# A change to a kernel

A Trainium2 kernel in Tile for eight cores. Each change is traced through the code before it is run; then its result is given, and at the end why.

## The inputs

From the reference program:

~~~python
kernel_name = 'mk_sandwich_d1_jaxref_r4_0b5ec1'
~~~

The reference program's inputs, by name, type and shape, before any split over the cores:

~~~text
L0_attn_inputs: bfloat16 [4, 1024, 256]
L0_attn_ln1_scale: bfloat16 [256]
L0_attn_ln1_bias: bfloat16 [256]
L0_attn_wq: bfloat16 [256, 16, 16]
L0_attn_wk: bfloat16 [256, 16, 16]
L0_attn_wv: bfloat16 [256, 16, 16]
L0_attn_wo: bfloat16 [16, 16, 256]
L0_attn_ln2_scale: bfloat16 [256]
L0_attn_ln2_bias: bfloat16 [256]
L0_attn_w1: bfloat16 [256, 1024]
L0_attn_b1: bfloat16 [1024]
L0_attn_w2: bfloat16 [1024, 256]
L0_attn_b2: bfloat16 [256]
L0_ffn_gate_w: bfloat16 [256, 8]
L0_ffn_sh_gate: bfloat16 [256, 512]
L0_ffn_sh_up: bfloat16 [256, 512]
L0_ffn_sh_down: bfloat16 [512, 256]
L0_ffn_rt_gate: bfloat16 [8, 256, 512]
L0_ffn_rt_up: bfloat16 [8, 256, 512]
L0_ffn_rt_down: bfloat16 [8, 512, 256]
~~~

## The kernel

This version passes the check below. Parts that the changes do not touch are left out, as marked.

~~~python
import concourse.bass as bass
import concourse.tile as tile
from concourse import mybir
from concourse.libnrt import PhysicalAddress, get_dma_mask_from_physical, logical_to_physical_core_id
F32 = mybir.dt.float32
BF = mybir.dt.bfloat16
I32 = mybir.dt.int32
ALU = mybir.AluOpType
ACTF = mybir.ActivationFunctionType
AX = mybir.AxisListType
I16 = mybir.dt.int16
POOL = mybir.EngineType.Pool
PE = mybir.EngineType.PE
ACT = mybir.EngineType.Activation
DVE = mybir.EngineType.DVE
CAP = 128
GROUPS = [list(range(8))]
def input_shard_spec():
    return {"L0_attn_inputs": (("core_a", "core_b"), "hbm", None)}
def _peers(arm):
    base = arm.logical - arm.logical % 8
    me = arm.logical % 8
    phys = [logical_to_physical_core_id(base + r, arm.node_id_4, trn_type="TRN2") for r in range(8)]
    return me, phys
def kernel(tc, ins, outs):
    nc = tc.nc
    out = outs[0]
    V, S, G, T, SP = nc.vector, nc.scalar, nc.gpsimd, nc.tensor, nc.sync
# ... lines 29 to 35 left out
    ):
        def bank(dt=F32, shape=None, name="mm"):
            return ps.tile(shape or [128, 512], dt, tag="mm", name=name)
        x = sb.tile([128, 4, 256], BF, name="x")
        xin = i["attn_inputs"][:, :, :].rearrange("o (b p) d -> p (o b) d", p=128)
        SP.dma_start(out=x[:, 0:2, :], in_=xin[:, 0:2, :])
        S.dma_start(out=x[:, 2:4, :], in_=xin[:, 2:4, :])
        wks = wts.tile([128, 2, 256], BF, name="wks")
        SP.dma_start(out=wks[:], in_=i["attn_wk"][:, :, :].rearrange("(k p) h m -> p k (h m)", p=128))
        lnp = cst.tile([128, 4, 2], BF, name="lnp")
        for n, nm in enumerate(["attn_ln1_scale", "attn_ln1_bias", "attn_ln2_scale", "attn_ln2_bias"]):
            SP.dma_start(out=lnp[:, n, :], in_=i[nm][:].rearrange("(k p) -> p k", p=128))
        wvs = wts.tile([128, 2, 256], BF, name="wvs")
        SP.dma_start(out=wvs[:], in_=i["attn_wv"][:, :, :].rearrange("(k p) h m -> p k (h m)", p=128))
        wqs = wts.tile([128, 2, 256], BF, name="wqs")
        SP.dma_start(out=wqs[:], in_=i["attn_wq"][:, :, :].rearrange("(k p) h m -> p k (h m)", p=128))
        wos = wts.tile([128, 2, 256], BF, name="wos")
        SP.dma_start(out=wos[:], in_=i["attn_wo"][:, :, :].rearrange("(g h) m d -> (h m) g d", g=2))
        b1b = cst.tile([128, 8], BF, name="b1b")
        SP.dma_start(out=b1b[:], in_=i["attn_b1"][:].rearrange("(k p) -> p k", p=128))
        b2r = cst.tile([1, 256], BF, name="b2r")
        SP.dma_start(out=b2r[:], in_=i["attn_b2"][:].rearrange("(o d) -> o d", o=1))
        w1s = wts.tile([128, 2, 1024], BF, name="w1s")
        SP.dma_start(out=w1s[:], in_=i["attn_w1"][:, :].rearrange("(k p) n -> p k n", p=128))
        w2s = wts.tile([128, 8, 256], BF, name="w2s")
        SP.dma_start(out=w2s[:], in_=i["attn_w2"][:, :].rearrange("(k p) n -> p k n", p=128))
        gws = wts.tile([128, 2, 8], BF, name="gws")
        SP.dma_start(out=gws[:], in_=i["ffn_gate_w"][:, :].rearrange("(k p) n -> p k n", p=128))
        shg = wts.tile([128, 2, 512], BF, name="shg")
        SP.dma_start(out=shg[:], in_=i["ffn_sh_gate"][:, :].rearrange("(k p) n -> p k n", p=128))
        shu = wts.tile([128, 2, 512], BF, name="shu")
        SP.dma_start(out=shu[:], in_=i["ffn_sh_up"][:, :].rearrange("(k p) n -> p k n", p=128))
        shd = wts.tile([128, 4, 256], BF, name="shd")
        SP.dma_start(out=shd[:], in_=i["ffn_sh_down"][:, :].rearrange("(k p) n -> p k n", p=128))
        rg, ru, rd = [], [], []
        for e in range(8):
            t = wts.tile([128, 2, 512], BF, name=f"rg{e}")
            SP.dma_start(out=t[:], in_=i["ffn_rt_gate"][e, :, :].rearrange("(k p) n -> p k n", p=128))
            rg.append(t)
            t = wts.tile([128, 2, 512], BF, name=f"ru{e}")
            SP.dma_start(out=t[:], in_=i["ffn_rt_up"][e, :, :].rearrange("(k p) n -> p k n", p=128))
            ru.append(t)
            t = wts.tile([128, 4, 256], BF, name=f"rd{e}")
            SP.dma_start(out=t[:], in_=i["ffn_rt_down"][e, :, :].rearrange("(k p) n -> p k n", p=128))
            rd.append(t)
        def ones(shape, name, dt=BF):
            t = cst.tile(shape, dt, name=name)
            G.memset(t[:], 1.0)
            return t
        def sel(ap, pattern, base, cm, op=ALU.is_ge, fill=0.0):
            G.affine_select(out=ap, in_=ap, pattern=pattern, compare_op=op, fill=fill, base=base, channel_multiplier=cm)
        wz = cst.tile([128, 512], BF, name="wz")
        V.memset(wz[:].bitcast(F32), 0.0)
        epst = cst.tile([128, 2], F32, name="epst")
        V.memset(epst[:, 0:1], 1e-5)
        V.memset(epst[:, 1:2], 1e-6)
        eps11 = cst.tile([128, 1], F32, name="eps11")
        V.memset(eps11[:], 1e-11)
        scr = cst.tile([1, 4], F32, name="scr")
        E5, E6 = epst[:, 0:1], epst[:, 1:2]
        ident = ones([128, 128], "ident")
# ... lines 97 to 100 left out
        par = cst.tile([128, 2], F32, name="par")
        mask32 = cst.tile([128, 2, 16], BF, name="mask32")
        mask128 = bd16[:].rearrange("p a b -> p (a b)")
        inc = ones([128, 512], "inc")
# ... lines 105 to 108 left out
        vbd = sb.tile([128, 8, 8, 2, 16], BF, name="vbd")
        G.memset(vbd[:].rearrange("p a b c d -> p (a b c d)").bitcast(F32), 0.0)
        zst = sb.tile([128, 34], F32, name="zst")
        G.memset(zst[:], 0.0)
        lnf = cst.tile([128, 4, 2], F32, name="lnf")
        pre = sb.tile([128, 34], F32, name="pre")
        gath = [sb.tile([128, 8, 256], BF, name=f"gath{b}") for b in range(4)]
        def stats_a(srcs, epsap, nm, scale=1.0):
            n = len(srcs)
            st = sb.tile([128, n, 6], F32, name=nm + "st")
            mv = sb.tile([128, n, 2], F32, name=nm + "mv")
            sd = sb.tile([128, n], F32, name=nm + "sd")
            for b in range(n):
                V.bn_stats(out=st[:, b, :], in_=srcs[b])
            for b in range(n):
                V.bn_aggr(out=mv[:, b, :], in_=st[:, b, :])
            S.activation(out=sd[:], in_=mv[:, :, 1], func=ACTF.Sqrt, bias=epsap, scale=scale)
            return mv, sd
        def stats_b(mv, sd, nm, neg=True):
            n = sd.shape[1]
            rs = sb.tile([128, n], F32, name=nm + "rs")
            V.reciprocal(out=rs[:], in_=sd[:])
            nm_ = None
            if neg:
                nm_ = sb.tile([128, n], F32, name=nm + "nm")
                V.scalar_tensor_tensor(out=nm_[:], in0=mv[:, :, 0], scalar=-1.0, in1=rs[:], op0=ALU.mult, op1=ALU.mult)
            return rs, nm_
        def prefetch(func, after):
            S.activation(out=scr[:, 0:1], in_=after, func=func, scale=0.0)
        def norm_act(dst, src, rs, nm_, b):
            S.activation(out=dst, in_=src, func=ACTF.Identity, scale=rs[:, b : b + 1], bias=nm_[:, b : b + 1])
        def norm_dve(dst, src, mv, rs, b):
            V.tensor_scalar(out=dst, in0=src, scalar1=mv[:, b, 0:1], scalar2=rs[:, b : b + 1], op0=ALU.subtract, op1=ALU.mult)
        def transpose_half(dst, src, h, scale, bias):
            pt = bank(BF, [128, 2, 256], name="tp")
            for k in range(2):
                for b in range(2):
                    T.transpose(pt[:, k, b * 128 : (b + 1) * 128], src[:, 2 * h + b, k * 128 : (k + 1) * 128], ident[:])
            hs_ = slice(h * 256, h * 256 + 256)
            V.tensor_scalar(out=dst[:, 0, hs_], in0=pt[:, 0, :], scalar1=scale[:, 0:1], scalar2=bias[:, 0:1], op0=ALU.mult, op1=ALU.add)
            S.activation(out=dst[:, 1, hs_], in_=pt[:, 1, :], func=ACTF.Identity, scale=scale[:, 1:2], bias=bias[:, 1:2])
        n1 = sb.tile([128, 4, 256], BF, name="n1")
        x0 = sb.tile([128, 4, 256], F32, name="x0", tag="f4", bufs=2)
        x0h = sb.tile([128, 4, 256], BF, name="x0h")
        x0l = sb.tile([128, 4, 256], BF, name="x0l")
        xT = sb.tile([128, 2, 512], BF, name="xT")
        phk = sb.tile([128, 4, 256], BF, name="phk")
        vt = sb.tile([128, 4, 256], BF, name="vt")
        Sb = sb.tile([128, 2, 8, 2, 16], BF, name="Sb")
        mine = sb.tile([128, 34], F32, name="mine")
        mineS = mine[:, 0:32].bitcast(BF).rearrange("p (g d) -> p g d", g=2)
        qT = sb.tile([128, 2, 512], BF, name="qT")
        kE = sb.tile([128, 2, 8, 2, 64], BF, name="kE")
        aT = sb.tile([128, 2, 512], BF, name="aT")
        pq = sb.tile([128, 2, 512], BF, name="pq")
        EPS = 0.001
        attn_order = tc.manual_schedule(engines={PE, ACT, DVE})
        attn_order.__enter__()
        def keep_warm(n):
            p = bank(name="warm")
            for _ in range(n):
                T.matmul(p[:], wz[:, 0:128], wz[:], start=True, stop=True)
        prefetch(ACTF.Sqrt, wz[0:1, 0:1])
        keep_warm(10)
        s0 = [stats_a([x[:, 2 * h + b, :] for b in range(2)], eps11[:], f"l1{h}", scale=1.0 + 1e-6) for h in range(2)]
# ... lines 174 to 178 left out
        V.tensor_copy(out=lnf[:], in_=lnp[:])
        sd0 = []
        for h in range(2):
            sd = sb.tile([128, 2], F32, name=f"l0sd{h}")
# ... lines 183 to 196 left out
        V.tensor_copy(out=mask32[:], in_=par[:].unsqueeze(2).to_broadcast([128, 2, 16]))
        for g in range(2):
            p = bank()
            for k in range(2):
                T.matmul(p[:], wqs[:, k, g * 128 : (g + 1) * 128], xT[:, k, :], start=k == 0, stop=k == 1)
            S.activation(out=qT[:, g, :], in_=p[:], func=ACTF.Relu)
            V.tensor_scalar(out=qT[:, g, :], in0=qT[:, g, :], scalar1=EPS, scalar2=None, op0=ALU.add)
        for h in range(2):
            mv = s0[h][0]
            r0 = sb.tile([128, 2], F32, name=f"l0rs{h}")
            V.reciprocal(out=r0[:], in_=sd0[h][:])
            for b in range(2):
                norm_dve(x0[:, 2 * h + b, :], x[:, 2 * h + b, :], mv, r0, b)
            G.tensor_copy(out=x0h[:, 2 * h : 2 * h + 2, :], in_=x0[:, 2 * h : 2 * h + 2, :])
            G.tensor_tensor(out=x0l[:, 2 * h : 2 * h + 2, :], in0=x0[:, 2 * h : 2 * h + 2, :], in1=x0h[:, 2 * h : 2 * h + 2, :], op=ALU.subtract)
        for g in range(2):
            pt = bank(BF, [128, 512], name="tp")
            for b in range(4):
                T.transpose(pt[:, b * 128 : (b + 1) * 128], phk[:, b, g * 128 : (g + 1) * 128], ident[:])
            for q in range(2):
                S.activation(out=kE[:, g, :, q, :], in_=pt[:].rearrange("p (c t) -> p c t", t=64), func=ACTF.Copy, scale=par[:, q : q + 1])
        for g in range(2):
            p = bank(name="cum")
            for b in range(4):
                T.matmul(p[:, b * 128 : 512], phk[:, b, g * 128 : g * 128 + 128], inc[:, 0 : 512 - b * 128], start=b == 0, stop=b == 3, skip_group_check=True)
            V.tensor_copy(out=mine[:, 32 + g : 33 + g], in_=p[:, 511:512])
            V.tensor_tensor(out=pq[:, g, :], in0=p[:], in1=qT[:, g, :], op=ALU.mult)
        for g in range(2):
            p = bank(name="st")
            pc = p[:, 0:256].rearrange("p (c d) -> p c d", d=32)
            for b in range(4):
                for c0, c1, rows in ((2 * b + 1, 8, 128), (2 * b, 2 * b + 1, 64)):
                    for j in range(4):
                        fs = slice(g * 128 + 32 * j, g * 128 + 32 * j + 32)
                        T.matmul(pc[32 * j : 32 * j + 32, c0:c1, :], phk[0:rows, b, fs], vt[0:rows, b, fs].unsqueeze(1).to_broadcast([rows, c1 - c0, 32]),
                                 start=b == 0 and rows == 128, stop=b == 3, skip_group_check=True)
# ... lines 233 to 244 left out
        for cc_ in range(2):
# ... lines 246 to 254 left out
        acc = [pa.tile([128, 512], F32, name=f"num{g}", tag=f"acc{g}") for g in range(2)]
        cm = causal[:].unsqueeze(1).to_broadcast([128, 8, 64])
        def scores(g):
            scs = [bank(name="sc") for _ in range(4)]
            for c in range(8):
                for j in range(4):
                    pr = slice(32 * j, 32 * j + 32)
                    T.matmul(scs[j][:, c * 64 : c * 64 + 64], kE[pr, g, c, :, :].rearrange("p q t -> p (q t)"), qT[pr, g, c * 64 : c * 64 + 64], start=True, stop=True)
            return scs
        def inter(g):
            for c in range(1, 8):
                for j in range(4):
                    pr = slice(32 * j, 32 * j + 32)
                    T.matmul(acc[g][pr, c * 64 : c * 64 + 64], Sb[pr, g, c - 1, :, :].rearrange("p q d -> p (q d)"), qT[pr, g, c * 64 : c * 64 + 64], start=c == 1, stop=False, skip_group_check=True)
        def masked(g, scs):
            A = [sb.tile([128, 8, 64], BF, name=f"A{g}{j}") for j in range(4)]
            raw = {}
            for j in (2, 3):
                raw[j] = sb.tile([128, 8, 64], BF, name=f"Ar{g}{j}")
                S.copy(out=raw[j][:], in_=scs[j][:].rearrange("p (c t) -> p c t", t=64))
            for j in (0, 1):
                V.tensor_tensor(out=A[j][:], in0=scs[j][:].rearrange("p (c t) -> p c t", t=64), in1=cm, op=ALU.mult)
            return A, raw
        def masked2(A, raw):
            for j in (2, 3):
                V.tensor_tensor(out=A[j][:], in0=raw[j][:], in1=cm, op=ALU.mult)
        def av(g, A):
            for c in range(8):
                for j in range(4):
                    T.matmul(acc[g][32 * j : 32 * j + 32, c * 64 : c * 64 + 64], vbd[:, c, g * 4 + j, :, :].rearrange("p q d -> p (q d)"), A[j][:, c, :], start=False, stop=False, skip_group_check=True)
        def prefix(g):
            for j in range(4):
                pr = slice(32 * j, 32 * j + 32)
                T.matmul(acc[g][pr, :], preS[pr, g, :], qT[pr, g, :], start=False, stop=True, skip_group_check=True)
            V.tensor_tensor(out=aT[:, g, :], in0=acc[g][:], in1=rden[g][:], op=ALU.mult)
# ... lines 290 to 293 left out
        bk = sb.tile([128, 2, 8], BF, name="bk")
        for g in range(2):
            V.tensor_scalar(out=bk[:, g, :], in0=bd16[:, :, 0], scalar1=pre[:, 32 + g : 33 + g], scalar2=None, op0=ALU.mult)
        den = bank(name="den")
# ... lines 298 to 303 left out
        rt = sb.tile([128, 8, 8], BF, name="rt")
# ... lines 305 to 308 left out
        rr16 = sb.tile([128, 8, 8, 16], BF, name="rr16")
        G.tensor_copy(out=rr16[:], in_=rt[:].unsqueeze(3).to_broadcast([128, 8, 8, 16]))
        av(0, A0)
        x2p = [bank(name="x2p") for h in range(2)]
        def x0_add(h):
            for b in range(2):
                o = x2p[h][:, b * 256 : b * 256 + 256]
                T.matmul(o, ident[:], x0h[:, 2 * h + b, :], start=b == 0, stop=False, skip_group_check=True)
                T.matmul(o, ident[:], x0l[:, 2 * h + b, :], start=False, stop=False, skip_group_check=True)
        x0_add(0)
        rden = []
        for g in range(2):
# ... lines 321 to 323 left out
            t = sb.tile([128, 512], F32, name=f"rden{g}")
# ... lines 325 to 331 left out
        identf = cst.tile([128, 128], F32, name="identf")
        G.tensor_copy(out=identf[:], in_=ident[:])
        ones128 = ones([128, 128], "ones128")
        tri = cst.tile([128, 128], BF, name="tri")
        G.tensor_tensor(out=tri[:], in0=inc[:, 0:128], in1=ident[:], op=ALU.subtract)
        iof = cst.tile([128, 1024], I16, name="iof")
        G.iota(iof[:], pattern=[[1, 1024]], base=0, channel_multiplier=0)
        iop = cst.tile([128, 8], F32, name="iop")
        G.iota(iop[:], pattern=[[128, 8]], base=0, channel_multiplier=1, allow_small_or_imprecise_dtypes=True)
        dwn = cst.tile([128, 8], F32, name="dwn")
        G.iota(dwn[:], pattern=[[-1, 8]], base=8, channel_multiplier=0, allow_small_or_imprecise_dtypes=True)
        e128 = cst.tile([128, 8], F32, name="e128")
        G.iota(e128[:], pattern=[[128, 8]], base=0, channel_multiplier=0, allow_small_or_imprecise_dtypes=True)
        b1f = cst.tile([128, 8], F32, name="b1f")
        G.tensor_copy(out=b1f[:], in_=b1b[:])
        x2 = sb.tile([128, 4, 256], F32, name="x2", tag="f4", bufs=2)
        x2h = sb.tile([128, 4, 256], BF, name="x2h")
        x2l = sb.tile([128, 4, 256], BF, name="x2l")
        n2 = sb.tile([128, 4, 256], BF, name="n2")
        yT = sb.tile([128, 2, 512], BF, name="yT")
        for h in range(2):
            for g in range(2):
                for b in range(2):
                    o = x2p[h][:, b * 256 : b * 256 + 256]
                    T.matmul(o, aT[:, g, (2 * h + b) * 128 : (2 * h + b + 1) * 128], wos[:, g, :], start=False, stop=g == 1, skip_group_check=True)
        def half(p, b):
            return p[:, b * 256 : b * 256 + 256]
        s2 = [stats_a([half(x2p[h], b) for b in range(2)], E6, f"l2{h}") for h in range(2)]
        for h in range(2):
            p, (mv, sd) = x2p[h], s2[h]
            rs, nm_ = stats_b(mv, sd, f"l2{h}", neg=h == 0)
            if h == 0:
                norm_act(n2[:, 0, :], half(p, 0), rs, nm_, 0)
            else:
                prefetch(ACTF.Gelu_apprx_tanh, sd[0:1, 0:1])
                norm_dve(n2[:, 2, :], half(p, 0), mv, rs, 0)
            norm_dve(n2[:, 2 * h + 1, :], half(p, 1), mv, rs, 1)
# ... lines 369 to 376 left out
        hid = sb.tile([128, 8, 512], BF, name="hid", tag="big")
# ... lines 378 to 383 left out
        x4 = sb.tile([128, 4, 256], F32, name="x4")
        n3 = sb.tile([128, 4, 256], F32, name="n3", tag="f4", bufs=2)
        hf = sb.tile([128, 4, 256], F32, name="hf", tag="f4", bufs=2)
        hh = sb.tile([128, 4, 256], BF, name="hh")
        hT = sb.tile([128, 2, 512], BF, name="hT")
        lT = sb.tile([128, 2, 512], BF, name="lT")
        x3p = [bank(name="x3p") for h in range(2)]
# ... lines 391 to 400 left out
        def x4_of(h, rs, nm_):
            for b in range(2):
                norm_act(n3[:, 2 * h + b, :], half(x3p[h], b), rs, nm_, b)
                V.tensor_tensor(out=x4[:, 2 * h + b, :], in0=n3[:, 2 * h + b, :], in1=x[:, 2 * h + b, :], op=ALU.add)
            return stats_a([x4[:, 2 * h + b, :] for b in range(2)], E5, f"l4{h}")
        def h_of(h, mv, sd):
            rs, _ = stats_b(mv, sd, f"l4{h}", neg=False)
            for b in range(2):
                norm_dve(hf[:, 2 * h + b, :], x4[:, 2 * h + b, :], mv, rs, b)
            G.tensor_copy(out=hh[:, 2 * h : 2 * h + 2, :], in_=hf[:, 2 * h : 2 * h + 2, :])
            pt = bank(F32, [128, 2, 256], name="ht")
            for b in range(2):
                for k in range(2):
                    T.transpose(pt[:, k, b * 128 : (b + 1) * 128], hf[:, 2 * h + b, k * 128 : (k + 1) * 128], identf[:])
            return pt
        def hT_of(h, pt):
            S.copy(out=hT[:, :, h * 256 : h * 256 + 256], in_=pt[:])
            V.tensor_tensor(out=lT[:, :, h * 256 : h * 256 + 256], in0=pt[:], in1=hT[:, :, h * 256 : h * 256 + 256], op=ALU.subtract)
        s3 = [stats_a([half(x3p[0], b) for b in range(2)], E5, "l30")]
        rs, nm_ = stats_b(*s3[0], "l30")
        s4 = [x4_of(0, rs, nm_)]
        s3.append(stats_a([half(x3p[1], b) for b in range(2)], E5, "l31"))
        keep_warm(9)
        pt0 = h_of(0, *s4[0])
        rs, nm_ = stats_b(*s3[1], "l31")
        s4.append(x4_of(1, rs, nm_))
        hT_of(0, pt0)
        prefetch(ACTF.Silu, s4[1][1][0:1, 0:1])
        keep_warm(6)
        pt1 = h_of(1, *s4[1])
        keep_warm(4)
        hT_of(1, pt1)
        attn_order.__exit__(None, None, None)
        route_order = tc.manual_schedule(engines={PE, ACT})
        route_order.__enter__()
        ffn = [pa.tile([128, 512], F32, name=f"ffn{n}", tag=f"acc{n}") for n in range(2)]
        def fo(b):
            return ffn[b // 2][:, (b % 2) * 256 : (b % 2) * 256 + 256]
        hs = sb.tile([128, 4, 512], BF, name="hs")
        def shared(m):
            pg, pu = bank(name="pg"), bank(name="pu")
            for w, p in ((shg, pg), (shu, pu)):
                for k in range(2):
                    T.matmul(p[:], w[:, k, m * 128 : (m + 1) * 128], hT[:, k, :], start=k == 0, stop=k == 1)
            sg = sb.tile([128, 512], BF, name="sg", bufs=2)
            S.activation(out=sg[:], in_=pg[:], func=ACTF.Silu)
            V.tensor_tensor(out=hs[:, m, :], in0=pu[:], in1=sg[:], op=ALU.mult)
# ... lines 448 to 452 left out
        mx = sb.tile([128, 4], F32, name="mx")
        V.tensor_reduce(out=mx[:], in_=lg3, axis=AX.X, op=ALU.max)
        eq = sb.tile([128, 4, 8], F32, name="eq")
        V.tensor_tensor(out=eq[:], in0=lg3, in1=mx[:].unsqueeze(2).to_broadcast([128, 4, 8]), op=ALU.is_equal)
        V.tensor_tensor(out=eq[:], in0=eq[:], in1=dwn[:].unsqueeze(1).to_broadcast([128, 4, 8]), op=ALU.mult)
        wm = sb.tile([128, 4], F32, name="wm")
        V.tensor_reduce(out=wm[:], in_=eq[:], axis=AX.X, op=ALU.max)
        oh = sb.tile([128, 4, 8], BF, name="oh")
        V.tensor_tensor(out=oh[:], in0=eq[:], in1=wm[:].unsqueeze(2).to_broadcast([128, 4, 8]), op=ALU.is_equal)
        sc = sb.tile([128, 4], F32, name="sc")
        S.activation(out=sc[:], in_=mx[:], func=ACTF.Tanh, scale=0.5)
        V.tensor_scalar(out=sc[:], in0=sc[:], scalar1=1.0, scalar2=0.5, op0=ALU.add, op1=ALU.mult)
        shared(0)
        rk = bank(name="rk")
        T.matmul(rk[:, 0:32], tri[:], oh[:].rearrange("p b e -> p (b e)"), start=True, stop=False, skip_group_check=True)
        for b in range(3):
            for b2 in range(b + 1, 4):
                T.matmul(rk[:, b2 * 8 : b2 * 8 + 8], ones128[:], oh[:, b, :], start=False, stop=(b == 2), skip_group_check=True)
        for b in range(4):
            T.matmul(rk[:, 32:40], ones128[:], oh[:, b, :], start=False, stop=b == 3, skip_group_check=True)
        rk3 = rk[:, 0:32].rearrange("p (b e) -> p b e", e=8)
        t2 = sb.tile([128, 4, 8], F32, name="t2")
        V.tensor_scalar(out=t2[:], in0=rk3, scalar1=CAP, scalar2=4096.0, op0=ALU.is_ge, op1=ALU.mult)
        V.tensor_tensor(out=t2[:], in0=t2[:], in1=e128[:].unsqueeze(1).to_broadcast([128, 4, 8]), op=ALU.add)
        u = sb.tile([128, 4, 2, 8], F32, name="u")
        V.tensor_tensor(out=u[:, :, 0, :], in0=rk3, in1=oh[:], op=ALU.mult)
        V.tensor_tensor(out=u[:, :, 1, :], in0=t2[:], in1=oh[:], op=ALU.mult)
        ps2 = sb.tile([128, 4, 2], F32, name="ps2")
        V.tensor_reduce(out=ps2[:], in_=u[:], axis=AX.X, op=ALU.add)
        pos = sb.tile([128, 4], F32, name="pos")
        V.tensor_tensor(out=pos[:], in0=ps2[:, :, 0], in1=ps2[:, :, 1], op=ALU.add)
        pb = sb.tile([128, 4, 2], BF, name="pb")
        V.tensor_copy(out=pb[:], in_=ps2[:])
        P = sb.tile([128, 4, 1024], BF, name="P", tag="big")
        prs = sb.tile([128, 512], I16, name="prs")
        PT = sb.tile([128, 8, 512], BF, name="PT")
        cnt = sb.tile([128, 1], F32, name="cnt")
        cnti = sb.tile([128, 1], I32, name="cnti")
        def build_P():
            for b in range(4):
                V.tensor_scalar(out=P[:, b, :], in0=iof[:], scalar1=pos[:, b : b + 1], scalar2=sc[:, b : b + 1], op0=ALU.is_equal, op1=ALU.mult)
        def build_prs():
            prow = bank(name="prow")
            for b in range(4):
                for n in range(2):
                    T.matmul(prow[:, b * 128 : b * 128 + 128], pb[:, b, n : n + 1].to_broadcast([128, 128]), ident[:], start=n == 0, stop=n == 1)
            V.tensor_copy(out=prs[:], in_=prow[:])
        def build_PT(e):
            V.tensor_scalar(out=PT[:, e, :], in0=prs[:], scalar1=iop[:, e : e + 1], scalar2=None, op0=ALU.is_equal)
        build_P()
        V.tensor_reduce(out=cnt[:], in_=rk[:, 32:40], axis=AX.X, op=ALU.max)
        V.tensor_copy(out=cnti[:], in_=cnt[:])
        shared(1)
        shared(2)
        shared(3)
        build_prs()
        for b in range(4):
            for m in range(4):
                T.matmul(fo(b), hs[:, m, b * 128 : (b + 1) * 128], shd[:, m, :], start=m == 0 and b % 2 == 0, stop=False, skip_group_check=True)
        route_order.__exit__(None, None, None)
        xs = sb.tile([128, 2, 1024], BF, name="xs")
        ye = sb.tile([128, 8, 256], BF, name="ye")
        def gather(n):
            for k in range(2):
                p = bank(name="gx")
                for b in range(4):
                    T.matmul(p[:], hh[:, b, k * 128 : (k + 1) * 128], P[:, b, n * 512 : n * 512 + 512], start=b == 0, stop=b == 3)
                if k == 0:
                    S.copy(out=xs[:, k, n * 512 : n * 512 + 512], in_=p[:])
                else:
                    V.tensor_copy(out=xs[:, k, n * 512 : n * 512 + 512], in_=p[:])
        def gate_up(e):
            pg, pu = bank(name="pg"), bank(name="pu")
            for w, p in ((rg[e], pg), (ru[e], pu)):
                for m in range(4):
                    for k in range(2):
                        T.matmul(p[:, m * 128 : (m + 1) * 128], w[:, k, m * 128 : (m + 1) * 128], xs[:, k, e * 128 : (e + 1) * 128], start=k == 0, stop=k == 1)
            sg = sb.tile([128, 512], BF, name="sg", bufs=2)
            S.activation(out=sg[:], in_=pg[:], func=ACTF.Silu)
            ae = sb.tile([128, 512], BF, name="ae", bufs=2)
            V.tensor_tensor(out=ae[:], in0=pu[:], in1=sg[:], op=ALU.mult)
            return ae, sg
        def down(e, ae):
            p = bank(name="py")
            for m in range(4):
                T.matmul(p[:, 0:256], ae[:, m * 128 : (m + 1) * 128], rd[e][:, m, :], start=m == 0, stop=m == 3)
            S.copy(out=ye[:, e, :], in_=p[:, 0:256])
        def unsort(e, last):
            for b in range(4):
                T.matmul(fo(b), PT[:, e, b * 128 : (b + 1) * 128], ye[:, e, :], start=False, stop=last, skip_group_check=True)
        with tc.manual_schedule(engines={PE, mybir.EngineType.Activation}):
            gather(0)
            ae = {0: gate_up(0)[0]}
            for e in range(1, 8):
                build_PT(e - 1)
# ... lines 548 to 556 left out
            build_PT(7)
# ... lines 558 to 560 left out
        yo = sb.tile([128, 4, 256], BF, name="yo")
        n5 = sb.tile([128, 4, 256], F32, name="n5", tag="f4", bufs=2)
        with tc.manual_schedule(engines={ACT, DVE}):
            s5, r5 = {}, {}
            def first(b):
                s5[b] = stats_a([fo(b)], E5, f"l5{b}")
            def second(b):
                r5[b] = stats_b(*s5[b], f"l5{b}")
                norm_act(n5[:, b, :], fo(b), *r5[b], 0)
            def third(b):
                (G if b in (1, 2) else V).tensor_tensor(out=yo[:, b, :], in0=n5[:, b, :], in1=x4[:, b, :], op=ALU.add)
# ... lines 572 to 591 left out
~~~

## The check

Each version is built for the chip and then run in the instruction-level simulator with its race detector on. The run must end, and the outputs must be finite and agree with the reference within bounds. A version can fail by a data race, a semaphore race, a deadlock, NaN or inf, wrong values, a read of memory that it has not written, or a refusal by the build. The simulator fills memory that was never written with NaN and refuses most reads of bytes that still belong to an earlier tile. Tile gives a tile its slot at its first write; tiles of one tag take their slots in the order in which the code first writes them, while other ready work may be reordered; a deadlock over slots is found when the kernel is built.

## Change 1, to the kernel above

~~~diff
--- before.py
+++ after.py
@@ -67,17 +67,9 @@
         SP.dma_start(out=shu[:], in_=i["ffn_sh_up"][:, :].rearrange("(k p) n -> p k n", p=128))
         shd = wts.tile([128, 4, 256], BF, name="shd")
         SP.dma_start(out=shd[:], in_=i["ffn_sh_down"][:, :].rearrange("(k p) n -> p k n", p=128))
-        rg, ru, rd = [], [], []
-        for e in range(8):
-            t = wts.tile([128, 2, 512], BF, name=f"rg{e}")
-            SP.dma_start(out=t[:], in_=i["ffn_rt_gate"][e, :, :].rearrange("(k p) n -> p k n", p=128))
-            rg.append(t)
-            t = wts.tile([128, 2, 512], BF, name=f"ru{e}")
-            SP.dma_start(out=t[:], in_=i["ffn_rt_up"][e, :, :].rearrange("(k p) n -> p k n", p=128))
-            ru.append(t)
-            t = wts.tile([128, 4, 256], BF, name=f"rd{e}")
-            SP.dma_start(out=t[:], in_=i["ffn_rt_down"][e, :, :].rearrange("(k p) n -> p k n", p=128))
-            rd.append(t)
+        rg = [wts.tile([128, 2, 512], BF, name=f"rg{e}") for e in range(8)]
+        ru = [wts.tile([128, 2, 512], BF, name=f"ru{e}") for e in range(8)]
+        rd = [wts.tile([128, 4, 256], BF, name=f"rd{e}") for e in range(8)]
         def ones(shape, name, dt=BF):
             t = cst.tile(shape, dt, name=name)
             G.memset(t[:], 1.0)
@@ -196,32 +188,6 @@
             V.tensor_reduce(out=par[:, q : q + 1], in_=bd16[:].rearrange("p (j q) m -> p q m j", q=2)[:, q, 0, :], axis=AX.X, op=ALU.add)
         V.tensor_copy(out=mask32[:], in_=par[:].unsqueeze(2).to_broadcast([128, 2, 16]))
         for g in range(2):
-            p = bank()
-            for k in range(2):
-                T.matmul(p[:], wqs[:, k, g * 128 : (g + 1) * 128], xT[:, k, :], start=k == 0, stop=k == 1)
-            S.activation(out=qT[:, g, :], in_=p[:], func=ACTF.Relu)
-            V.tensor_scalar(out=qT[:, g, :], in0=qT[:, g, :], scalar1=EPS, scalar2=None, op0=ALU.add)
-        for h in range(2):
-            mv = s0[h][0]
-            r0 = sb.tile([128, 2], F32, name=f"l0rs{h}")
-            V.reciprocal(out=r0[:], in_=sd0[h][:])
-            for b in range(2):
-                norm_dve(x0[:, 2 * h + b, :], x[:, 2 * h + b, :], mv, r0, b)
-            G.tensor_copy(out=x0h[:, 2 * h : 2 * h + 2, :], in_=x0[:, 2 * h : 2 * h + 2, :])
-            G.tensor_tensor(out=x0l[:, 2 * h : 2 * h + 2, :], in0=x0[:, 2 * h : 2 * h + 2, :], in1=x0h[:, 2 * h : 2 * h + 2, :], op=ALU.subtract)
-        for g in range(2):
-            pt = bank(BF, [128, 512], name="tp")
-            for b in range(4):
-                T.transpose(pt[:, b * 128 : (b + 1) * 128], phk[:, b, g * 128 : (g + 1) * 128], ident[:])
-            for q in range(2):
-                S.activation(out=kE[:, g, :, q, :], in_=pt[:].rearrange("p (c t) -> p c t", t=64), func=ACTF.Copy, scale=par[:, q : q + 1])
-        for g in range(2):
-            p = bank(name="cum")
-            for b in range(4):
-                T.matmul(p[:, b * 128 : 512], phk[:, b, g * 128 : g * 128 + 128], inc[:, 0 : 512 - b * 128], start=b == 0, stop=b == 3, skip_group_check=True)
-            V.tensor_copy(out=mine[:, 32 + g : 33 + g], in_=p[:, 511:512])
-            V.tensor_tensor(out=pq[:, g, :], in0=p[:], in1=qT[:, g, :], op=ALU.mult)
-        for g in range(2):
             p = bank(name="st")
             pc = p[:, 0:256].rearrange("p (c d) -> p c d", d=32)
             for b in range(4):
@@ -229,7 +195,10 @@
                     for j in range(4):
                         fs = slice(g * 128 + 32 * j, g * 128 + 32 * j + 32)
                         T.matmul(pc[32 * j : 32 * j + 32, c0:c1, :], phk[0:rows, b, fs], vt[0:rows, b, fs].unsqueeze(1).to_broadcast([rows, c1 - c0, 32]),
-                                 start=b == 0 and rows == 128, stop=b == 3, skip_group_check=True)
+                                 start=b == 0 and rows == 128, stop=False, skip_group_check=True)
+            for b in range(4):
+                T.matmul(p[:, 256:257], phk[:, b, g * 128 : g * 128 + 128], inc[:, 511:512], start=False, stop=b == 3, skip_group_check=True)
+            V.tensor_copy(out=mine[:, 32 + g : 33 + g], in_=p[:, 256:257])
             V.tensor_tensor(out=Sb[:, g, :, :, :].rearrange("p c q d -> p c (q d)"), in0=p[:, 0:256].rearrange("p (c d) -> p c d", d=32),
                             in1=mask32[:].rearrange("p q d -> p (q d)").unsqueeze(1).to_broadcast([128, 8, 32]), op=ALU.mult)
             V.tensor_copy(out=mineS[:, g, :], in_=Sb[:, g, 7, :, :].rearrange("p q d -> p (q d)"))
@@ -242,6 +211,32 @@
                           dma_engine_mask=get_dma_mask_from_physical(phys[me], phys[me ^ 1]))
         cc.wait_inc(cc.sems[0], 16, acquire=[pre[:]])
         preS = pre[:, 0:32].bitcast(BF).rearrange("p (g d) -> p g d", g=2)
+        for g in range(2):
+            p = bank()
+            for k in range(2):
+                T.matmul(p[:], wqs[:, k, g * 128 : (g + 1) * 128], xT[:, k, :], start=k == 0, stop=k == 1)
+            S.activation(out=qT[:, g, :], in_=p[:], func=ACTF.Relu)
+            V.tensor_scalar(out=qT[:, g, :], in0=qT[:, g, :], scalar1=EPS, scalar2=None, op0=ALU.add)
+        for g in range(2):
+            pt = bank(BF, [128, 512], name="tp")
+            for b in range(4):
+                T.transpose(pt[:, b * 128 : (b + 1) * 128], phk[:, b, g * 128 : (g + 1) * 128], ident[:])
+            pt3 = pt[:].rearrange("p (c t) -> p c t", t=64)
+            S.activation(out=kE[:, g, :, 0, :], in_=pt3, func=ACTF.Copy, scale=par[:, 0:1])
+            V.tensor_scalar(out=kE[:, g, :, 1, :], in0=pt3, scalar1=par[:, 1:2], scalar2=None, op0=ALU.mult)
+        for h in range(2):
+            mv = s0[h][0]
+            r0 = sb.tile([128, 2], F32, name=f"l0rs{h}")
+            V.reciprocal(out=r0[:], in_=sd0[h][:])
+            for b in range(2):
+                norm_dve(x0[:, 2 * h + b, :], x[:, 2 * h + b, :], mv, r0, b)
+            G.tensor_copy(out=x0h[:, 2 * h : 2 * h + 2, :], in_=x0[:, 2 * h : 2 * h + 2, :])
+            G.tensor_tensor(out=x0l[:, 2 * h : 2 * h + 2, :], in0=x0[:, 2 * h : 2 * h + 2, :], in1=x0h[:, 2 * h : 2 * h + 2, :], op=ALU.subtract)
+        for g in range(2):
+            p = bank(name="cum")
+            for b in range(4):
+                T.matmul(p[:, b * 128 : 512], phk[:, b, g * 128 : g * 128 + 128], inc[:, 0 : 512 - b * 128], start=b == 0, stop=b == 3, skip_group_check=True)
+            V.tensor_tensor(out=pq[:, g, :], in0=p[:], in1=qT[:, g, :], op=ALU.mult)
         for cc_ in range(2):
             p = bank()
             for c in range(4):
@@ -294,6 +289,12 @@
         bk = sb.tile([128, 2, 8], BF, name="bk")
         for g in range(2):
             V.tensor_scalar(out=bk[:, g, :], in0=bd16[:, :, 0], scalar1=pre[:, 32 + g : 33 + g], scalar2=None, op0=ALU.mult)
+        V.tensor_copy(out=rg[0][0:1, 0, 0:16], in_=bk[0:1, :, :].rearrange("p g h -> p (g h)"))
+        with tc.manual_schedule(engines={mybir.EngineType.SP}):
+            for e in range(8):
+                SP.dma_start(out=rg[e][:], in_=i["ffn_rt_gate"][e, :, :].rearrange("(k p) n -> p k n", p=128))
+                SP.dma_start(out=ru[e][:], in_=i["ffn_rt_up"][e, :, :].rearrange("(k p) n -> p k n", p=128))
+                SP.dma_start(out=rd[e][:], in_=i["ffn_rt_down"][e, :, :].rearrange("(k p) n -> p k n", p=128))
         den = bank(name="den")
         for g in range(2):
             for b in range(4):
@@ -340,8 +341,8 @@
         G.iota(iop[:], pattern=[[128, 8]], base=0, channel_multiplier=1, allow_small_or_imprecise_dtypes=True)
         dwn = cst.tile([128, 8], F32, name="dwn")
         G.iota(dwn[:], pattern=[[-1, 8]], base=8, channel_multiplier=0, allow_small_or_imprecise_dtypes=True)
-        e128 = cst.tile([128, 8], F32, name="e128")
-        G.iota(e128[:], pattern=[[128, 8]], base=0, channel_multiplier=0, allow_small_or_imprecise_dtypes=True)
+        e128r = cst.tile([1, 32], BF, name="e128r")
+        G.iota(e128r[:], pattern=[[0, 4], [128, 8]], base=0, channel_multiplier=0, allow_small_or_imprecise_dtypes=True)
         b1f = cst.tile([128, 8], F32, name="b1f")
         G.tensor_copy(out=b1f[:], in_=b1b[:])
         x2 = sb.tile([128, 4, 256], F32, name="x2", tag="f4", bufs=2)
@@ -356,16 +357,26 @@
                     T.matmul(o, aT[:, g, (2 * h + b) * 128 : (2 * h + b + 1) * 128], wos[:, g, :], start=False, stop=g == 1, skip_group_check=True)
         def half(p, b):
             return p[:, b * 256 : b * 256 + 256]
-        s2 = [stats_a([half(x2p[h], b) for b in range(2)], E6, f"l2{h}") for h in range(2)]
-        for h in range(2):
-            p, (mv, sd) = x2p[h], s2[h]
-            rs, nm_ = stats_b(mv, sd, f"l2{h}", neg=h == 0)
-            if h == 0:
-                norm_act(n2[:, 0, :], half(p, 0), rs, nm_, 0)
-            else:
-                prefetch(ACTF.Gelu_apprx_tanh, sd[0:1, 0:1])
-                norm_dve(n2[:, 2, :], half(p, 0), mv, rs, 0)
-            norm_dve(n2[:, 2 * h + 1, :], half(p, 1), mv, rs, 1)
+        st2 = [sb.tile([128, 2, 6], F32, name=f"l2{h}st") for h in range(2)]
+        mv2 = [sb.tile([128, 2, 2], F32, name=f"l2{h}mv") for h in range(2)]
+        sd2 = [sb.tile([128, 2], F32, name=f"l2{h}sd") for h in range(2)]
+        def st2_of(h, b):
+            V.bn_stats(out=st2[h][:, b, :], in_=half(x2p[h], b))
+            if b == 1:
+                for b_ in range(2):
+                    V.bn_aggr(out=mv2[h][:, b_, :], in_=st2[h][:, b_, :])
+                S.activation(out=sd2[h][:], in_=mv2[h][:, :, 1], func=ACTF.Sqrt, bias=E6)
+        st2_of(0, 0)
+        st2_of(0, 1)
+        st2_of(1, 0)
+        rs, nm_ = stats_b(mv2[0], sd2[0], "l20")
+        st2_of(1, 1)
+        norm_act(n2[:, 0, :], half(x2p[0], 0), rs, nm_, 0)
+        prefetch(ACTF.Gelu_apprx_tanh, sd2[1][0:1, 0:1])
+        norm_dve(n2[:, 1, :], half(x2p[0], 1), mv2[0], rs, 1)
+        rs, _ = stats_b(mv2[1], sd2[1], "l21", neg=False)
+        for b in range(2):
+            norm_dve(n2[:, 2 + b, :], half(x2p[1], b), mv2[1], rs, b)
         keep_warm(8)
         for h in range(2):
             transpose_half(yT, n2, h, lnf[:, 2, :], lnf[:, 3, :])
@@ -398,15 +409,27 @@
             for b in range(2):
                 for m in range(8):
                     T.matmul(half(x3p[h], b), hid[:, m, (2 * h + b) * 128 : (2 * h + b + 1) * 128], w2s[:, m, :], start=False, stop=m == 7, skip_group_check=True)
-        def x4_of(h, rs, nm_):
-            for b in range(2):
-                norm_act(n3[:, 2 * h + b, :], half(x3p[h], b), rs, nm_, b)
-                V.tensor_tensor(out=x4[:, 2 * h + b, :], in0=n3[:, 2 * h + b, :], in1=x[:, 2 * h + b, :], op=ALU.add)
-            return stats_a([x4[:, 2 * h + b, :] for b in range(2)], E5, f"l4{h}")
-        def h_of(h, mv, sd):
-            rs, _ = stats_b(mv, sd, f"l4{h}", neg=False)
-            for b in range(2):
-                norm_dve(hf[:, 2 * h + b, :], x4[:, 2 * h + b, :], mv, rs, b)
+        ffn = [pa.tile([128, 512], F32, name=f"ffn{n}", tag=f"acc{n}") for n in range(2)]
+        def fo(b):
+            return ffn[b // 2][:, (b % 2) * 256 : (b % 2) * 256 + 256]
+        hs = sb.tile([128, 4, 512], BF, name="hs")
+        def shared_mm(m, pg, pu, c0, c1):
+            for w, p in ((shg, pg), (shu, pu)):
+                for k in range(2):
+                    T.matmul(p[:, c0:c1], w[:, k, m * 128 : (m + 1) * 128], hT[:, k, c0:c1], start=k == 0, stop=k == 1)
+        sgs = {}
+        def shared_silu(m, pg):
+            sgs[m] = sb.tile([128, 512], BF, name="sg", bufs=3)
+            S.activation(out=sgs[m][:], in_=pg[:], func=ACTF.Silu)
+        def shared_mul(m, pu):
+            V.tensor_tensor(out=hs[:, m, :], in0=pu[:], in1=sgs[m][:], op=ALU.mult)
+        def n3_of(h, b, rs, nm_):
+            norm_act(n3[:, 2 * h + b, :], half(x3p[h], b), rs, nm_, b)
+        def x4_of(h, b):
+            V.tensor_tensor(out=x4[:, 2 * h + b, :], in0=n3[:, 2 * h + b, :], in1=x[:, 2 * h + b, :], op=ALU.add)
+        def hf_of(h, b, mv, rs):
+            norm_dve(hf[:, 2 * h + b, :], x4[:, 2 * h + b, :], mv, rs, b)
+        def tr_of(h):
             G.tensor_copy(out=hh[:, 2 * h : 2 * h + 2, :], in_=hf[:, 2 * h : 2 * h + 2, :])
             pt = bank(F32, [128, 2, 256], name="ht")
             for b in range(2):
@@ -415,41 +438,49 @@
             return pt
         def hT_of(h, pt):
             S.copy(out=hT[:, :, h * 256 : h * 256 + 256], in_=pt[:])
+        def lT_of(h, pt):
             V.tensor_tensor(out=lT[:, :, h * 256 : h * 256 + 256], in0=pt[:], in1=hT[:, :, h * 256 : h * 256 + 256], op=ALU.subtract)
-        s3 = [stats_a([half(x3p[0], b) for b in range(2)], E5, "l30")]
-        rs, nm_ = stats_b(*s3[0], "l30")
-        s4 = [x4_of(0, rs, nm_)]
-        s3.append(stats_a([half(x3p[1], b) for b in range(2)], E5, "l31"))
+        mv30, sd30 = stats_a([half(x3p[0], b) for b in range(2)], E5, "l30")
+        rs30, nm30 = stats_b(mv30, sd30, "l30")
+        mv31, sd31 = stats_a([half(x3p[1], b) for b in range(2)], E5, "l31")
+        n3_of(0, 0, rs30, nm30)
+        n3_of(0, 1, rs30, nm30)
+        x4_of(0, 0)
+        x4_of(0, 1)
+        rs31, nm31 = stats_b(mv31, sd31, "l31")
+        mv40, sd40 = stats_a([x4[:, b, :] for b in range(2)], E5, "l40")
+        n3_of(1, 0, rs31, nm31)
+        n3_of(1, 1, rs31, nm31)
         keep_warm(9)
-        pt0 = h_of(0, *s4[0])
-        rs, nm_ = stats_b(*s3[1], "l31")
-        s4.append(x4_of(1, rs, nm_))
+        rs40, _ = stats_b(mv40, sd40, "l40", neg=False)
+        hf_of(0, 0, mv40, rs40)
+        hf_of(0, 1, mv40, rs40)
+        pt0 = tr_of(0)
+        x4_of(1, 0)
+        x4_of(1, 1)
+        mv41, sd41 = stats_a([x4[:, 2 + b, :] for b in range(2)], E5, "l41")
         hT_of(0, pt0)
-        prefetch(ACTF.Silu, s4[1][1][0:1, 0:1])
-        keep_warm(6)
-        pt1 = h_of(1, *s4[1])
-        keep_warm(4)
+        prefetch(ACTF.Silu, sd41[0:1, 0:1])
+        pgu = [(bank(name="pg"), bank(name="pu")) for m in range(2)]
+        for m in range(2):
+            shared_mm(m, *pgu[m], 0, 256)
+        rs41, _ = stats_b(mv41, sd41, "l41", neg=False)
+        hf_of(1, 0, mv41, rs41)
+        hf_of(1, 1, mv41, rs41)
+        lT_of(0, pt0)
+        keep_warm(2)
+        pt1 = tr_of(1)
         hT_of(1, pt1)
-        attn_order.__exit__(None, None, None)
-        route_order = tc.manual_schedule(engines={PE, ACT})
-        route_order.__enter__()
-        ffn = [pa.tile([128, 512], F32, name=f"ffn{n}", tag=f"acc{n}") for n in range(2)]
-        def fo(b):
-            return ffn[b // 2][:, (b % 2) * 256 : (b % 2) * 256 + 256]
-        hs = sb.tile([128, 4, 512], BF, name="hs")
-        def shared(m):
-            pg, pu = bank(name="pg"), bank(name="pu")
-            for w, p in ((shg, pg), (shu, pu)):
-                for k in range(2):
-                    T.matmul(p[:], w[:, k, m * 128 : (m + 1) * 128], hT[:, k, :], start=k == 0, stop=k == 1)
-            sg = sb.tile([128, 512], BF, name="sg", bufs=2)
-            S.activation(out=sg[:], in_=pg[:], func=ACTF.Silu)
-            V.tensor_tensor(out=hs[:, m, :], in0=pu[:], in1=sg[:], op=ALU.mult)
+        lT_of(1, pt1)
+        for m in range(2):
+            shared_mm(m, *pgu[m], 256, 512)
         lg = bank(name="lg")
         for b in range(4):
             for n, (t, k) in enumerate(((hT, 0), (hT, 1), (lT, 0), (lT, 1))):
                 T.matmul(lg[:, b * 8 : b * 8 + 8], t[:, k, b * 128 : (b + 1) * 128], gws[:, k, :], start=n == 0, stop=n == 3)
         lg3 = lg[:, 0:32].rearrange("p (b e) -> p b e", e=8)
+        for m in range(2):
+            shared_silu(m, pgu[m][0])
         mx = sb.tile([128, 4], F32, name="mx")
         V.tensor_reduce(out=mx[:], in_=lg3, axis=AX.X, op=ALU.max)
         eq = sb.tile([128, 4, 8], F32, name="eq")
@@ -461,55 +492,47 @@
         V.tensor_tensor(out=oh[:], in0=eq[:], in1=wm[:].unsqueeze(2).to_broadcast([128, 4, 8]), op=ALU.is_equal)
         sc = sb.tile([128, 4], F32, name="sc")
         S.activation(out=sc[:], in_=mx[:], func=ACTF.Tanh, scale=0.5)
-        V.tensor_scalar(out=sc[:], in0=sc[:], scalar1=1.0, scalar2=0.5, op0=ALU.add, op1=ALU.mult)
-        shared(0)
+        pgu.append((bank(name="pg"), bank(name="pu")))
+        shared_mm(2, *pgu[2], 0, 512)
         rk = bank(name="rk")
-        T.matmul(rk[:, 0:32], tri[:], oh[:].rearrange("p b e -> p (b e)"), start=True, stop=False, skip_group_check=True)
+        oh2 = oh[:].rearrange("p b e -> p (b e)").unsqueeze(1).to_broadcast([128, 2, 32])
+        T.matmul(rk[:, 0:64].rearrange("p (n f) -> p n f", n=2), tri[:], oh2, start=True, stop=False, skip_group_check=True)
+        T.matmul(rk[:, 32:64], ones128[0:1, :], e128r[:], start=False, stop=False, skip_group_check=True)
         for b in range(3):
             for b2 in range(b + 1, 4):
-                T.matmul(rk[:, b2 * 8 : b2 * 8 + 8], ones128[:], oh[:, b, :], start=False, stop=(b == 2), skip_group_check=True)
+                T.matmul(rk[:, 0:64].rearrange("p (n f) -> p n f", n=2)[:, :, b2 * 8 : b2 * 8 + 8], ones128[:],
+                         oh[:, b, :].unsqueeze(1).to_broadcast([128, 2, 8]), start=False, stop=False, skip_group_check=True)
         for b in range(4):
-            T.matmul(rk[:, 32:40], ones128[:], oh[:, b, :], start=False, stop=b == 3, skip_group_check=True)
-        rk3 = rk[:, 0:32].rearrange("p (b e) -> p b e", e=8)
-        t2 = sb.tile([128, 4, 8], F32, name="t2")
-        V.tensor_scalar(out=t2[:], in0=rk3, scalar1=CAP, scalar2=4096.0, op0=ALU.is_ge, op1=ALU.mult)
-        V.tensor_tensor(out=t2[:], in0=t2[:], in1=e128[:].unsqueeze(1).to_broadcast([128, 4, 8]), op=ALU.add)
-        u = sb.tile([128, 4, 2, 8], F32, name="u")
-        V.tensor_tensor(out=u[:, :, 0, :], in0=rk3, in1=oh[:], op=ALU.mult)
-        V.tensor_tensor(out=u[:, :, 1, :], in0=t2[:], in1=oh[:], op=ALU.mult)
-        ps2 = sb.tile([128, 4, 2], F32, name="ps2")
-        V.tensor_reduce(out=ps2[:], in_=u[:], axis=AX.X, op=ALU.add)
+            T.matmul(rk[:, 64:72], ones128[:], oh[:, b, :], start=False, stop=b == 3, skip_group_check=True)
+        shared_mul(0, pgu[0][1])
+        V.tensor_scalar(out=sc[:], in0=sc[:], scalar1=1.0, scalar2=0.5, op0=ALU.add, op1=ALU.mult)
+        ov = sb.tile([128, 4, 8], F32, name="ov")
+        V.scalar_tensor_tensor(out=ov[:], in0=rk[:, 0:32].rearrange("p (b e) -> p b e", e=8), scalar=CAP, in1=oh[:], op0=ALU.is_ge, op1=ALU.mult)
+        pe_ = sb.tile([128, 4, 8], F32, name="pe")
+        V.tensor_tensor(out=pe_[:], in0=rk[:, 32:64].rearrange("p (b e) -> p b e", e=8), in1=oh[:], op=ALU.mult)
+        V.scalar_tensor_tensor(out=pe_[:], in0=ov[:], scalar=4096.0, in1=pe_[:], op0=ALU.mult, op1=ALU.add)
         pos = sb.tile([128, 4], F32, name="pos")
-        V.tensor_tensor(out=pos[:], in0=ps2[:, :, 0], in1=ps2[:, :, 1], op=ALU.add)
-        pb = sb.tile([128, 4, 2], BF, name="pb")
-        V.tensor_copy(out=pb[:], in_=ps2[:])
+        V.tensor_reduce(out=pos[:], in_=pe_[:], axis=AX.X, op=ALU.add)
         P = sb.tile([128, 4, 1024], BF, name="P", tag="big")
         prs = sb.tile([128, 512], I16, name="prs")
         PT = sb.tile([128, 8, 512], BF, name="PT")
-        cnt = sb.tile([128, 1], F32, name="cnt")
-        cnti = sb.tile([128, 1], I32, name="cnti")
-        def build_P():
-            for b in range(4):
-                V.tensor_scalar(out=P[:, b, :], in0=iof[:], scalar1=pos[:, b : b + 1], scalar2=sc[:, b : b + 1], op0=ALU.is_equal, op1=ALU.mult)
+        def build_P(n):
+            for b in range(4):
+                V.tensor_scalar(out=P[:, b, n * 512 : n * 512 + 512], in0=iof[:, n * 512 : n * 512 + 512], scalar1=pos[:, b : b + 1], scalar2=sc[:, b : b + 1],
+                                op0=ALU.is_equal, op1=ALU.mult)
         def build_prs():
             prow = bank(name="prow")
             for b in range(4):
-                for n in range(2):
-                    T.matmul(prow[:, b * 128 : b * 128 + 128], pb[:, b, n : n + 1].to_broadcast([128, 128]), ident[:], start=n == 0, stop=n == 1)
+                T.matmul(prow[:, b * 128 : b * 128 + 128], pos[:, b : b + 1].to_broadcast([128, 128]), identf[:], start=True, stop=True)
             V.tensor_copy(out=prs[:], in_=prow[:])
         def build_PT(e):
             V.tensor_scalar(out=PT[:, e, :], in0=prs[:], scalar1=iop[:, e : e + 1], scalar2=None, op0=ALU.is_equal)
-        build_P()
-        V.tensor_reduce(out=cnt[:], in_=rk[:, 32:40], axis=AX.X, op=ALU.max)
-        V.tensor_copy(out=cnti[:], in_=cnt[:])
-        shared(1)
-        shared(2)
-        shared(3)
-        build_prs()
-        for b in range(4):
-            for m in range(4):
-                T.matmul(fo(b), hs[:, m, b * 128 : (b + 1) * 128], shd[:, m, :], start=m == 0 and b % 2 == 0, stop=False, skip_group_check=True)
-        route_order.__exit__(None, None, None)
+        build_P(0)
+        shared_mul(1, pgu[1][1])
+        pgu.append((bank(name="pg"), bank(name="pu")))
+        shared_mm(3, *pgu[3], 0, 512)
+        for m in (2, 3):
+            shared_silu(m, pgu[m][0])
         xs = sb.tile([128, 2, 1024], BF, name="xs")
         ye = sb.tile([128, 8, 256], BF, name="ye")
         def gather(n):
@@ -540,11 +563,24 @@
         def unsort(e, last):
             for b in range(4):
                 T.matmul(fo(b), PT[:, e, b * 128 : (b + 1) * 128], ye[:, e, :], start=False, stop=last, skip_group_check=True)
-        with tc.manual_schedule(engines={PE, mybir.EngineType.Activation}):
-            gather(0)
+        gather(0)
+        shared_mul(2, pgu[2][1])
+        shared_mul(3, pgu[3][1])
+        build_prs()
+        build_PT(0)
+        build_P(1)
+        cnt = sb.tile([128, 1], F32, name="cnt")
+        V.tensor_reduce(out=cnt[:], in_=rk[:, 64:72], axis=AX.X, op=ALU.max)
+        cnti = sb.tile([128, 1], I32, name="cnti")
+        V.tensor_copy(out=cnti[:], in_=cnt[:])
+        for b in range(4):
+            for m in range(4):
+                T.matmul(fo(b), hs[:, m, b * 128 : (b + 1) * 128], shd[:, m, :], start=m == 0 and b % 2 == 0, stop=False, skip_group_check=True)
+        attn_order.__exit__(None, None, None)
+        with tc.manual_schedule(engines={PE, ACT}):
             ae = {0: gate_up(0)[0]}
             for e in range(1, 8):
-                build_PT(e - 1)
+                build_PT(e)
                 if e == 3:
                     gather(1)
                 a, sg = gate_up(e)
@@ -554,7 +590,6 @@
                 down(e - 1, ae[e - 1])
                 if e >= 2:
                     unsort(e - 2, False)
-            build_PT(7)
             down(7, ae[7])
             unsort(6, False)
             unsort(7, True)
@@ -568,7 +603,7 @@
                 r5[b] = stats_b(*s5[b], f"l5{b}")
                 norm_act(n5[:, b, :], fo(b), *r5[b], 0)
             def third(b):
-                (G if b in (1, 2) else V).tensor_tensor(out=yo[:, b, :], in0=n5[:, b, :], in1=x4[:, b, :], op=ALU.add)
+                V.tensor_tensor(out=yo[:, b, :], in0=n5[:, b, :], in1=x4[:, b, :], op=ALU.add)
             for step, b in ((first, 0), (first, 1), (second, 0), (first, 2), (second, 1), (third, 0), (first, 3), (second, 2), (third, 1),
                             (second, 3), (third, 2), (third, 3)):
                 step(b)
~~~

### Trace

1. The diff in order.
 - Loader: `rg`, `ru`, `rd` become 24 unwritten tiles in `wts`; their 24 DMAs move.
 - Phase A: the q projection, x0 norms, `kE` transposes and `cum` go after `cc.wait_inc`. The k total becomes column 256 of the `st` bank. Half of `kE` moves to DVE.
 - After `bk`: a DVE copy into `rg[0]`, then the DMAs under an SP manual schedule.
 - `e128` [128,8] becomes `e128r` [1,32] BF.
 - LN2 is unrolled; `n3_of`, `x4_of`, `hf_of`, `tr_of`, `lT_of` are split out; `ffn`, `hs` are declared earlier.
 - Shared-expert chunks m=0 and m=1 run in column halves; tag `sg` asks for 3 bufs.
 - Routing: `rk` holds rank, rank+128e and counts; `pos` comes from one reduce; `prow` uses fp32.
 - `build_P` splits in two; `build_PT(0)`, `gather(0)` precede the loop; `third` is all DVE.

2. Does column 256 of `st` begin from stale bits? For g=0, b=0 the matmuls over `c0=1, c1=8, rows=128` have `start=True` for j=0..3, one per 32-partition quadrant. The Trainium skill's PSUM page says that such a matmul clears the bits of the whole 2 KiB bank on the quadrants it writes, so after j=3 column 256 is clear on all 128 partitions. The other chunk matmuls touch columns 0–255 only. Then `T.matmul(p[:, 256:257], ..., start=False)` overwrites at b=0 and adds at b=1..3. The value is the sum of phk over all 512 tokens if `inc[:, 511:512]` is all ones; the old code read column 511, summing `inc[:,511]`, `[:,383]`, `[:,255]`, `[:,127]`, the same total for an upper-triangular `inc`. `mine[:, 32+g]` is written within the g loop, before the send.

3. Does anything read `qT`, `kE`, `pq` or `x0h` before the moved writers? Outside the moved blocks, the printed readers are `scores`, `inter`, `prefix` and `x0_add`, all after `for cc_ in range(2)`. `mineS` needs only `Sb`, from `p` and `mask32`. The exchange therefore no longer depends on q at all. DVE reads of bf16 PSUM in `V.tensor_scalar(out=kE[:, g, :, 1, :], in0=pt3, ...)` are legal, and the output is SBUF.

4. Can the delayed weight DMAs hang or race? `V.tensor_copy(out=rg[0][0:1, 0, 0:16], in_=bk[...])` copies 16 bf16 of one partition, [1,16] to [1,16]. The first DMA rewrites all of `rg[0]`, a tracked write after write, and the other 23 follow it on SP. `bk` needs `pre`, which needs the peer's send; the peer's send needs `mine` or `zst`, with none of these weights. Their first reader, `gate_up(0)`, is far later. The SP schedule nests in one over PE, ACT and DVE; the engine sets are disjoint. Whether the builder takes nesting is not shown.

5. LN2: `st2_of(1,0)` then `(1,1)` fills both columns of `st2[1]` before its aggregates; `sd2[0]` exists before `stats_b(mv2[0], ...)`. All four `n2` blocks are written: 0 by ACT, 1, 2, 3 by DVE.

6. Is a PSUM slot cycle possible? `pa` has two accumulator tags, so at most six banks remain for `mm`; the count is in a left-out line, and six is assumed.
 - At the early halves: `pt0`, pg0, pu0, pg1, pu1 are live, five. The `x3p` banks were last read by `n3_of`, earlier in ACT order.
 - `keep_warm(2)` takes the sixth and frees it by its own matmuls; `pt1` takes that, and `pt0` goes after `lT_of(0)`, which waits on no later PE work.
 - `lg` takes a slot after `lT_of(0)` frees `pt0`. pg2, pu2 take what the Silu of pg0, pg1 and `lT_of(1)` free. Then pu0, pu1, pg2, pu2, `rk`: five.
 - DVE's `shared_mul(0)` and `(1)` free pu0, pu1; pg3, pu3 make pg2, pu2, `rk`, pg3, pu3. `gather(0)` takes one free slot, and one that Silu of pg2 frees. `rk` is held to `cnt`, but `prow` has pg3's or another released slot.
 Nothing on DVE or ACT waits for a PE instruction behind the blocked one.

7. Does the second half destroy the first? `shared_mm(m, ..., 256, 512)` starts with `start=True` in the same bank. That clears bits, not data, and columns 0–255 already finished at k=1. Both halves read the `hT` columns written by `hT_of(0)` and `hT_of(1)`.

8. Tag `sg`: the early tiles say `bufs=3`, the unchanged `gate_up` says `bufs=2`. With only two slots, would Silu 2 block? Slot 0 is released by `shared_mul(0)`, slot 1 by `shared_mul(1)`; both precede `gather(0)` on DVE and need no later Silu. Either count makes progress. A refusal of unequal counts is a builder matter that no line shows.

9. `rk`: the first matmul has output [128,2,32] and a zero-step source of the same shape, so columns 0–31 and 32–63 each get the strict within-block rank. `ones128[0:1, :]` with `e128r` is K=1 and adds 128e to columns 32–63. Values 0..896 in steps of 128 are exact in bf16, and the pattern 4×8 fills 32. For b=0, b2=1..3 earlier blocks are added to both copies; b=2 adds only b2=3. Columns 64–71 have clear bits at the first count matmul, so it overwrites, then three add.

10. Position: `ov=(rank>=128)*oh`, `pe=(rank+128e)*oh`, then `4096*ov+pe`, reduced over 8. A token of rank 5 in expert 3 gives 389; one of rank 130 in expert 0 gives 4226. The old code gave the same. Each instruction has at most one PSUM tensor. `prow` now is fp32 `pos` broadcast against `identf`, one nonzero product per sum, so integers survive; each b has its own 128 columns with start, and int16 holds them.

11. Is every P and PT half written before use? `build_P(0)` precedes `gather(0)`; `build_P(1)` precedes `gather(1)` at e=3. PT(0) is built before the loop, PT(1)..PT(7) at e=1..7; `unsort(e-2)` and the last two find them. `P` reuses `hid`'s tag after the w2 matmuls, earlier in PE order.

12. Tag `f4`: the order stays x0, x2, n3, hf, n5. `n3` and `hf` live together in two slots. `n5` waits for `n3`, whose last reader `x4_of(1,1)` is long past. `third` on DVE waits for ACT's `norm_act`, issued before it in each step.

13. Removed names `e128`, `t2`, `u`, `ps2`, `pb`, `s2`, `shared` have no printed reader left; left-out lines cannot be checked.

14. The riskiest new access is column 256 of the `st` bank, closed by the four quadrant starts at b=0. What remains is acceptance by the builder: the nested SP schedule and the unequal `sg` counts. No printed line shows a fault, so a pass is the forecast, with a build refusal as the likeliest alternative.

Verdict before the run: it passes the check (chance of passing: 77 in 100).

### Result

The version was refused by the build.

~~~text
AssertionError: In a pool, same tags must have the same bufs, align_bytes and offset, but bufs 2 != 3 or align_bytes 32 != 32 or offset None != None for sg
~~~

## Trying a fix

The message says that tiles of one tag in a pool must agree in `bufs`, and that tag `sg` is asked for with 2 and with 3; its `align_bytes` 32 and `offset` None agree. Both requests fall to pool `sb`, where the tag defaults to the name. The change gave `shared_silu` the line `sgs[m] = sb.tile([128, 512], BF, name="sg", bufs=3)`, while `gate_up` kept `bufs=2`, the count that the removed `shared` also had. Steps 8 and 14 left this open as the builder's matter. A repair that keeps the one tag has to give both the same count. Three keeps the extra buffer that the change introduced, so the line in `gate_up` is raised. Among the printed tiles `f4` asks for 2 everywhere and `ae` has one request, so no other printed tag has the slip.

~~~diff
--- before.py
+++ after.py
@@ -551,5 +551,5 @@
                     for k in range(2):
                         T.matmul(p[:, m * 128 : (m + 1) * 128], w[:, k, m * 128 : (m + 1) * 128], xs[:, k, e * 128 : (e + 1) * 128], start=k == 0, stop=k == 1)
-            sg = sb.tile([128, 512], BF, name="sg", bufs=2)
+            sg = sb.tile([128, 512], BF, name="sg", bufs=3)
             S.activation(out=sg[:], in_=pg[:], func=ACTF.Silu)
             ae = sb.tile([128, 512], BF, name="ae", bufs=2)
~~~

Both `sg` requests now say 3, so the assertion has nothing to compare unequal. The extra slot over the earlier kernel costs 1 KiB per partition, which likely fits. A third slot adds no wait. The SP schedule had been entered before the refused tile was requested, so nesting alone did not stop the trace. Still untested are scheduling at the exits, the six assumed `mm` banks, the fp32 `prow` matmuls and the left-out readers of removed names. Chance of passing: 83 in 100.

The patched version passed the check.

The run confirms that equal `sg` counts satisfy the builder and that the patched version builds and passes; it was not run on a chip. The patch cures the fault for the check and gives up no part of the change, for one more slot of 1 KiB per partition than the kernel before it had. The pass also answers the forecast's doubts about the schedule exits and the slots. The printed lines show no other place to mend.

## Why change 1 failed

A tag has one set of slots in its pool, so every request for it has to ask for the same `bufs`, `align_bytes` and `offset`; the builder's assertion states this rule. A tile without `tag=` takes its tag from its name, so helpers far apart in the code can share one. Before the change `shared` and `gate_up` asked for equal counts, which protected these lines.

On a chip. The build refuses this version, so no program exists and nothing reaches a chip.

The trace in hindsight. Step 8 went wrong. It quoted both counts, "the early tiles say `bufs=3`, the unchanged `gate_up` says `bufs=2`", then asked only whether two slots would block, and closed with "A refusal of unequal counts is a builder matter that no line shows". It left the disagreement itself undecided. The printed code pointed the other way: `f4` says `bufs=2` at x0, x2, n3, hf and n5, and `sg` said 2 at both places before the change. Step 14 listed this as one of two open points with the builder, yet forecast a pass. Its "No printed line shows a fault" is false: both `sg` requests are printed.

Step 4's open question about nesting the SP schedule is answered: the patched version keeps it and passes, so the builder takes it.

Step 2's argument on cleared bits stands: the starting matmuls write columns 32–255, the other chunk matmuls stay within 0–255, and none of them writes column 256.

To carry over. When a change adds a tile, or alters `bufs`, `align_bytes` or `offset` on one, and its tag, given or taken from its name, is requested elsewhere in the same pool, find every other request for that tag, unchanged helpers included, and compare the three values: the build refuses any difference.
